# A change to a kernel

A Trainium2 kernel in raw Bass for eight cores. Each change is traced through the code before it is run; then its result is given, and at the end why.

## The inputs

From the reference program:

~~~python
kernel_name = 'mk_adj_ffn_d1_adj_r2_69e2d6'
~~~

The reference program's inputs, by name, type and shape, before any split over the cores:

~~~text
x: float32 [8, 1024, 256]
adj: int32 [8, 1024, 1024]
L0_gnn_attn_w: float32 [3, 512]
L0_gnn_attn_b: float32 [3]
L0_gnn_W1: float32 [3, 256, 1024]
L0_gnn_b1: float32 [3, 1024]
L0_gnn_W2: float32 [3, 1024, 256]
L0_gnn_b2: float32 [3, 256]
L0_gnn_g1: float32 [3, 256]
L0_gnn_beta1: float32 [3, 256]
L0_gnn_g2: float32 [3, 256]
L0_gnn_beta2: float32 [3, 256]
L0_ffn_ln_g: float32 [256]
L0_ffn_ln_b: float32 [256]
L0_ffn_attn_w: float32 [256, 256]
L0_ffn_attn_b: float32 [256]
L0_ffn_gate_w: float32 [8, 256]
L0_ffn_fc1_w: float32 [8, 1024, 256]
L0_ffn_fc1_b: float32 [8, 1024]
L0_ffn_fc2_w: float32 [8, 256, 1024]
L0_ffn_fc2_b: float32 [8, 256]
L0_ffn_next_w: float32 [256, 256]
L0_ffn_next_b: float32 [256]
~~~

## The kernel

This version passes the check below. Parts that the changes do not touch are left out, as marked.

~~~python
from contextlib import ExitStack
import concourse.bass as bass
from concourse import mybir
P = 128
F32 = mybir.dt.float32
BF16 = mybir.dt.bfloat16
F16 = mybir.dt.float16
I32 = mybir.dt.int32
ALU = mybir.AluOpType
ACT = mybir.ActivationFunctionType
CORES = 8
EPS = 1e-5
SLOPE = 0.2
NOT_NBR = 2.0 ** 100
LEAST = -(2.0 ** 120)
W_SCALE, IN_SCALE = 2.0 ** 8, 2.0 ** 4
def adj_ffn_kernel(nc, x, adj, attn_rows, attn_b, w1, w2, bias1, b2_rows, rows, norm_cols, ffn_cols, out_cols,
                   attn_w, next_w, eye, out):
    N, D = x.shape
    NT = N // P
    L = attn_rows.shape[0]
# ... lines 22 to 25 left out
    UR = 4
    U = UR * P
    HALVES = NT // UR
# ... lines 29 to 35 left out
    with ExitStack() as ctx:
        def sb(name, shape, dt=F32):
            return ctx.enter_context(nc.sbuf_tensor(name, shape, dt))
        def sem(name):
            return ctx.enter_context(nc.semaphore(name))
        X = sb("X", [P, NT, D + 1])
        nbr = sb("nbr", [P, NT, N], BF16)
# ... lines 43 to 51 left out
        row_s = sb("row_s", [P, L, 4, D])
        attn_row = sb("attn_row", [P, L, 2, D])
# ... lines 54 to 56 left out
        ident = sb("ident", [P, P])
# ... lines 58 to 63 left out
        attn_bias = sb("attn_bias", [P, L])
        k_dot = sb("k_dot", [P, L, 2])
        neg_sum = sb("neg_sum", [P, L, 2])
        s_raw = sb("s_raw", [P, NT, 2])
# ... lines 68 to 80 left out
        near_sum = sb("near_sum", [P, UR, D + 1])
        factor = sb("factor", [P, UR])
        rden = sb("rden", [P, NT])
        NORMS = 4
        stats = sb("stats", [P, NORMS, NT, 6])
        mv = sb("mv", [P, NORMS, NT, 2])
        var_e = sb("var_e", [P, NORMS, NT])
        rstd = sb("rstd", [P, NORMS, NT])
        shift = sb("shift", [P, NORMS, NT])
        neg_half = sb("neg_half", [P, NT])
        eps_row = sb("eps_row", [P, NT])
        act_tick = sb("act_tick", [P, 1])
# ... lines 93 to 98 stand in the diff
        late = prob_words[:, NT * U:2 * NT * U].rearrange("p (s d u) -> p s d u", d=KD, u=U)
# ... lines 100 to 105 stand in the diff
        agg = [ctx.enter_context(nc.psum_tensor(f"agg{i}", [P, 512], F32)) for i in range(UR)]
        ff = [ctx.enter_context(nc.psum_tensor(f"ff{i}", [P, 512], F32)) for i in range(2)]
        work = [ctx.enter_context(nc.psum_tensor(f"work{i}", [P, 512], F32)) for i in range(2)]
        s_bank = (agg[2], work[1])
        g_bank = (ff[0], work[0])
        h_bank = ff[1]
        near_g_bank, near_h_bank = work[0], agg[0]
        turn_bank = ((agg[2], agg[3]), (agg[0], agg[1]))
        sum_bank = (agg, (ff[0], ff[1], agg[0], agg[1]))
        def hid_bank(u, k):
            if u < GNN:
                return ((work[0], work[1], agg[2], agg[3]), (work[0], agg[0], agg[1], work[1]))[u % HALVES][k % HID_BANKS]
            return ((work[0], work[1], agg[2], agg[3]), (work[0], work[1], agg[0], agg[1]))[u - GNN][k % HID_BANKS]
        def nbr_bank(it):
# ... lines 120 to 126 stand in the diff
        chunk_in = [sem(f"chunk_in{i}") for i in range(W_BUFS)]
        xin_loaded = sem("xin_loaded")
        stored = sem("stored")
        ident_ready = sem("ident_ready")
        norm_consts = sem("norm_consts")
# ... lines 132 to 138 stand in the diff
        nbrt_ready = sem("nbrt_ready")
        var_ready = [sem(f"var_ready{i}") for i in range(NORMS + 1)]
        rstd_ready = [sem(f"rstd_ready{i}") for i in range(NORMS + 1)]
        shift_ready = [sem(f"shift_ready{i}") for i in range(NORMS + 1)]
        START = NORMS
        xn_ready = [sem(f"xn_ready{i}") for i in range(HALVES)]
        s_ready = sem("s_ready")
        s_done = sem("s_done")
        s_copied = sem("s_copied")
        cols_ready = sem("cols_ready")
        guard_ready = sem("guard_ready")
# ... lines 150 to 192 left out
        table_loaded = sem("table_loaded")
        dve_step = sem("dve_step")
# ... lines 195 to 201 left out
        def masks_before(u, t, by_dve):
            by = lambda v, n: sum((i in DVE_MASKS[v]) == by_dve for i in range(n))
            return sum(by(v, NT) for v in range(u)) + by(u, t + 1)
# ... lines 205 to 212 stand in the diff
                s, i = divmod(c, CHUNKS)
                if c >= W_BUFS:
                    sp.wait_ge(w_split, c - W_BUFS + 1)
                if i < W1_CHUNKS:
                    k = W_CHUNK // HID
                    src = w1[s].rearrange("(k p) n -> p k n", p=P)[:, i * k:(i + 1) * k]
                else:
# ... lines 220 to 233 stand in the diff
            for dst, src in ((bias1s[:], bias1), (norm_col[:], norm_cols), (ffn_col[:], ffn_cols), (out_col[:], out_cols),
                             (attn_row[:, 1:L], attn_rows[1:L].partition_broadcast(P)),
                             (attn_ws[:], attn_w.rearrange("(k p) n -> p k n", p=P)),
                             (next_ws[:], next_w.rearrange("(k p) n -> p k n", p=P))):
                sp.dma_start(dst, src).then_inc(consts_in, 16)
# ... lines 239 to 245 stand in the diff
                for i, (a, b) in enumerate(OUT_COLS[f]):
                    for n in range(KD):
                        sp.wait_ge(out_ready, (f + i) * KD + n + 1)
                        sp.dma_start(out[n, :, f * U + a:f * U + b], oT[:, f, n, a:b]).then_inc(stored, 16)
            sp.wait_ge(stored, (1 + HALVES) * KD * 16)
        @block.gpsimd
        def _(pool):
            steps = [0]
            def step(ins):
                steps[0] += 1
                ins.then_inc(pool_step, 1)
                pool.wait_ge(pool_step, steps[0])
            def power(kind, a, b, count):
                which = kind % NORMS
                pool.wait_ge(var_ready[kind], count)
                step(pool.tensor_tensor(var_e[:, which, a:b], mv[:, which, a:b, 1], eps_row[:, a:b], ALU.add))
                pool.tensor_tensor(rstd[:, which, a:b], var_e[:, which, a:b], neg_half[:, a:b], ALU.pow)\
                    .then_inc(rstd_ready[kind], 1)
            def own_edge(it):
                pool.wait_ge(nbr_made, it + 1)
                own = nbr[:, it, it * P:(it + 1) * P]
                pool.tensor_tensor(own, own, off_diag[:], ALU.mult).then_inc(nbr_ready, 1)
            def mask(u, t):
                l, half = divmod(u, HALVES)
# ... lines 270 to 274 left out
                pool.tensor_tensor(prob[:, 1 - half, t], prob[:, 1 - half, t], nbr_t[:, t, half * U:(half + 1) * U], ALU.subtract)\
                    .then_inc(masked, 1)
            def add_b2(u, r):
                l, half = divmod(u, HALVES)
                t = half * UR + r
                pool.wait_ge(turn_done, (u + 1) * KD)
                step(pool.tensor_tensor(h[:, t], h[:, t], row_s[:, l, 0], ALU.mult))
                pool.tensor_tensor(h[:, t], h[:, t], row_s[:, l, 1], ALU.add).then_inc(eb_ready, 1)
            def affine(u, r):
                l, half = divmod(u, HALVES)
                t = half * UR + r
                pool.wait_ge(z_ready, u * UR + r + 1)
                step(pool.tensor_tensor(X[:, t, 0:D], h[:, t], row_s[:, l, 2], ALU.mult))
                pool.tensor_tensor(X[:, t, 0:D], X[:, t, 0:D], row_s[:, l, 3] if l < L - 1 else x_in[:, t], ALU.add)\
                    .then_inc(x_ready, 1)
            pool.memset(neg_half[:], -0.5).then_inc(norm_consts, 1)
# ... lines 291 to 318 stand in the diff
                for r in range(UR):
                    power(0, r, r + 1, A * UR + r + 1)
# ... lines 321 to 331 stand in the diff
                    add_b2(B, r)
                for half in range(HALVES):
                    u, t0 = HALVES * l + half, half * UR
                    if l < L - 1 and half:
                        for do, r in ((power, 0), (mask, 0), (power, 1), (affine, 0), (power, 2), (mask, 1), (power, 3), (mask, 2),
                                      (affine, 1), (affine, 2), (mask, 3), (affine, 3)):
                            if do is power:
                                power(1, t0 + r, t0 + r + 1, u * UR + r + 1)
                            else:
                                do(u if do is affine else u + 1, r)
                    elif half == 0:
                        for r in range(UR + 1):
                            if r < UR:
                                power(1, t0 + r, t0 + r + 1, u * UR + r + 1)
# ... lines 346 to 359 left out
        def _(dve):
# ... lines 361 to 363 left out
            def step(ins):
                steps[0] += 1
                ins.then_inc(dve_step, 1)
                return steps[0]
            def need(n):
                dve.wait_ge(dve_step, n)
            def reduce(in0, in1, op0, op1, start, accum):
                junks[0] += 1
                slot = junks[0] % 2
                if junk_steps[slot]:
                    need(junk_steps[slot])
                n = in0.shape[-1]
                junk_steps[slot] = step(dve.tensor_tensor_reduce(junk[:, slot, 0:n], in0, in1, 1.0, start, op0, op1, accum))
                return junk_steps[slot]
            def ask_rstd(kind, t, src, done=True):
                which = kind % NORMS
                need(step(dve.bn_stats(stats[:, which, t], src)))
                ins = dve.bn_aggr(mv[:, which, t], stats[:, which, t])
                if done:
                    ins.then_inc(var_ready[kind], 1)
            def make_shift(kind, a, b):
# ... lines 385 to 393 stand in the diff
                step(dve.scalar_tensor_tensor(s8[:, a:b], s_ij[:, a:b, 1], 1.0 - SLOPE, zero_row[:, a:b], ALU.mult, ALU.add))
                step(dve.scalar_tensor_tensor(s2[:, a:b], s_ij[:, a:b, 1], SLOPE, zero_row[:, a:b], ALU.mult, ALU.add))
                dve.scalar_tensor_tensor(c8[:, a:b], s_ij[:, a:b, 0], attn_bias[:, l:l + 1], rise_row[:, a:b], ALU.add, ALU.mult)\
                    .then_inc(cols_ready, 1)
# ... lines 398 to 406 stand in the diff
                    need(first_max[it])
                n = reduce(s_row, nbr[:, it, half * U:(half + 1) * U], ALU.subtract, ALU.max,
                           u_half[:, 0, it:it + 1] if half else LEAST, u_half[:, half, it:it + 1])
                if not half:
                    first_max[it] = n
            first_max = [0] * NT
            LATE_ROWS = (range(UR, NT), range(UR + 2, NT), range(UR + 2, NT))
            def make_guard(a, b, um, g, h, done):
                c = c8[:, a:b]
                need(steps[0])
                step(dve.scalar_tensor_tensor(g_part[:, a:b], um, -SLOPE, c, ALU.mult, ALU.add))
                need(step(dve.scalar_tensor_tensor(h_part[:, a:b], um, -1.0, c, ALU.mult, ALU.subtract)))
                step(dve.scalar_tensor_tensor(g, um, -1.0, g_part[:, a:b], ALU.mult, ALU.min))
                dve.scalar_tensor_tensor(h, um, -SLOPE, h_part[:, a:b], ALU.mult, ALU.min).then_inc(done, 1)
            def guard(u):
                a, b = u % HALVES * UR, (u % HALVES + 1) * UR
                dve.wait_ge(cols_ready, u + 1)
                make_guard(a, b, u_half[:, 1, a:b], G[:, a:b], H[:, a:b], guard_ready)
                if u >= HALVES and u % HALVES == 0:
                    need(steps[0])
                    dve.tensor_tensor(G_drop[:], G[:, a:b], near_G[:], ALU.subtract).then_inc(drop_ready, 1)
            def guard_near(l):
                dve.wait_ge(cols_ready, l * HALVES + 1)
                make_guard(0, UR, u_half[:, 0, 0:UR], near_G[:], near_H[:], near_guard)
            def scores(u, t):
                l, half = divmod(u, HALVES)
                bank = g_bank[half]
                if l and half == 0 and t < UR:
                    bank = near_g_bank
                    if t == 0:
                        dve.wait_ge(near_bcast, l)
                        dve.wait_ge(near_h_copied, l)
                        dve.wait_ge(cols_ready, l * HALVES + 1)
                elif t == (UR if l and half == 0 else 0):
                    dve.wait_ge(bcast_done, u + 1)
                    dve.wait_ge(h_copied, u + 1)
                    dve.wait_ge(cols_ready, (l + 1) * HALVES if u else 1)
                if u == 0 and t == UR:
                    dve.wait_ge(cols_ready, HALVES)
                dve.scalar_tensor_tensor(prob[:, 1 - half, t], bank[:, 0:U], s8[:, t:t + 1], H_row[:, half], ALU.add, ALU.max)\
                    .then_inc(t_ready, 1)
                if t in DVE_MASKS[u]:
                    if u < HALVES:
                        dve.wait_ge(nbrt_ready, (half + 1) * UR)
                    dve.wait_ge(t_ready, u * NT + t + 1)
                    dve.tensor_tensor(prob[:, 1 - half, t], prob[:, 1 - half, t], nbr_t[:, t, half * U:(half + 1) * U], ALU.subtract)\
                        .then_inc(dve_masked, 1)
            def first_sums(u, rows):
                l, half = divmod(u, HALVES)
                near = l and half == 0
                done = {}
                for r in rows:
                    dve.wait_ge(agg_done, u * UR + r + 1)
                    if near:
                        dve.wait_ge(near_moved, (l - 1) * UR + r + 1)
# ... lines 462 to 469 stand in the diff
                    if near:
                        need(done[r])
                    done[r] = step(dve.reciprocal(rden[:, tile[r]:tile[r] + 1], sums[r][:, D:D + 1]))
                for r in rows:
                    need(done[r])
                    dve.scalar_tensor_tensor(h[:, tile[r]], sums[r][:, 0:D], rden[:, tile[r]:tile[r] + 1], X[:, tile[r], 0:D],
                                             ALU.mult, ALU.add).then_inc(agg_moved, 1)
                for r in rows:
                    dve.wait_ge(agg_moved, u * UR + r + 1)
                    done[r] = step(dve.bn_stats(stats[:, 0, tile[r]], h[:, tile[r]]))
                for r in rows:
                    need(done[r])
                    dve.bn_aggr(mv[:, 0, tile[r]], stats[:, 0, tile[r]]).then_inc(var_ready[0], 1)
            def first_shift(u, r):
                dve.wait_ge(rstd_ready[0], u * UR + r + 1)
                t = u % HALVES * UR + r
                make_shift(0, t, t + 1)
            def turned_low(u, d):
                l, half = divmod(u, HALVES)
                dve.wait_ge(hT_high, u * KD + d + 1)
                dve.tensor_tensor(inT[:, half, 1, d], turn_bank[half][d][:, 0:U], inT[:, half, 0, d], ALU.subtract).then_inc(hT_low, 1)
            def hidden_low(u, k):
                dve.wait_ge(hid_high, u * KH + k + 1)
                dve.tensor_tensor(hid[:, k, 1], hid_bank(u, k)[:, 0:U], hid[:, k, 0], ALU.subtract).then_inc(hid_low, 1)
            def split_low(c):
                s, i = divmod(c, CHUNKS)
                w, i = divmod(i, W1_CHUNKS)
# ... lines 497 to 499 left out
                dve.scalar_tensor_tensor(low, chunk[:, c % W_BUFS], W_SCALE, high, ALU.mult, ALU.subtract).then_inc(w_split, 1)
            def second_sum(u, r):
                l, half = divmod(u, HALVES)
# ... lines 503 to 508 left out
            def second_stats(u, r):
# ... lines 510 to 516 left out
                dve.bn_aggr(mv[:, 1, t], stats[:, 1, t]).then_inc(var_ready[1], 1)
# ... lines 518 to 521 left out
            def second_shift(u, r):
# ... lines 523 to 526 left out
                dve.wait_ge(rstd_ready[1], u * UR + r + 1)
# ... lines 528 to 531 left out
            def front_stats(f, r):
                dve.wait_ge(x_ready, (GNN - HALVES + f) * UR + r + 1)
                ask_rstd(2, f * UR + r, X[:, f * UR + r, 0:D])
            def front_first(f, r):
                t = f * UR + r
                dve.wait_ge(rstd_ready[2], t + 1)
                dve.tensor_scalar(h[:, t], X[:, t, 0:D], mv[:, 2, t, 0:1], rstd[:, 2, t:t + 1], ALU.subtract, ALU.mult)\
# ... lines 539 to 541 left out
            def front_shift(f, r):
                t = f * UR + r
                dve.wait_ge(rstd_ready[3], t + 1)
                make_shift(3, t, t + 1)
            def front_second(f, r):
                t = f * UR + r
                dve.wait_ge(rstd_ready[3], t + 1)
                dve.tensor_scalar(z2[:, t], h[:, t], mv[:, 3, t, 0:1], rstd[:, 3, t:t + 1], ALU.subtract, ALU.mult)\
                    .then_inc(front_ready, 1)
            def attention_out(f):
                for d in range(KD):
                    dve.wait_ge(attn_done, f * KD + d + 1)
                    dve.wait_ge(front_moved, f * 3 * KD + d + 1)
                    n = step(dve.scalar_tensor_tensor(xfT[:, d], work[d][:, 0:U], ffn_col[:, 2, d:d + 1], xfT[:, d],
                                                      ALU.add, ALU.add))
                    need(n)
                    need(step(dve.tensor_scalar(inT[:, f, 0, d], xfT[:, d], IN_SCALE, None, ALU.mult)))
                    dve.scalar_tensor_tensor(inT[:, f, 1, d], xfT[:, d], IN_SCALE, inT[:, f, 0, d], ALU.mult, ALU.subtract)\
                        .then_inc(xa_split, 1)
            def output(f):
                dve.wait_ge(front_moved, (f + 1) * 3 * KD)
                for i, (a, b) in enumerate(OUT_COLS[f]):
                    for n in range(KD):
                        dve.wait_ge(o_gelu, (f + i) * KD + n + 1)
# ... lines 566 to 571 stand in the diff
                    need(steps[0])
                    step(dve.tensor_tensor(attn_bias[:, 1:L], attn_bias[:, 1:L], k_dot[:, 1:L, 0], ALU.add))
                if part == 1:
                    for i in range(1, L):
                        for w in range(2):
                            step(dve.tensor_tensor(attn_row[:, i, w], attn_row[:, i, w], row_s[:, i - 1, 2], ALU.mult))
                if part == 2:
                    need(steps[0])
                    step(dve.tensor_reduce(neg_sum[:, 1:L], attn_row[:, 1:L], mybir.AxisListType.X, ALU.add))
                if part == 3:
                    need(steps[0])
                    step(dve.tensor_tensor(attn_bias[:, 1:L], attn_bias[:, 1:L], k_dot[:, 1:L, 1], ALU.add))
# ... lines 584 to 590 stand in the diff
                                                   ALU.mult, ALU.subtract)))
                dve.wait_ge(rstd_ready[START], HALVES)
                return dve.scalar_tensor_tensor(s_ij[:, a:b, w], s_mid[:, a:b, w], -1.0, rstd[:, 0, a:b], ALU.mult, ALU.mult)
# ... lines 594 to 605 stand in the diff
                ins.then_inc(var_ready[START], 1)
                if half == 0:
                    dve.wait_ge(attn_row_in, 16)
                    step(dve.tensor_reduce(neg_sum[:, 0:1], attn_row[:, 0:1], mybir.AxisListType.X, ALU.add))
                start_dots(1, half * UR, (half + 1) * UR)
# ... lines 611 to 617 stand in the diff
                chunks = iter(range(*splits(l)))
                if l == 0:
                    for it in range(0, UR, 2):
                        for half in range(HALVES):
                            row_max(l, half, it)
# ... lines 623 to 638 stand in the diff
                    for it in range(UR):
                        row_max(l, 1, it)
                    guard(A)
                    scores(A, UR - 1)
                    row_max(l, 1, UR)
                    scores(A, UR)
                    row_max(l, 1, UR + 1)
                    scores(A, UR + 1)
                    for it in late:
                        row_max(l, 0, it)
                        if it == late[0]:
                            scores(A, UR + 2)
                        row_max(l, 1, it)
                    guard(B)
                    scores(A, UR + 3)
                for t in range(NT):
                    scores(B, t)
                if l == 0:
                    dve.wait_ge(consts_in, 7 * 16)
                    dve.tensor_scalar(norm_col[:], norm_col[:], IN_SCALE, None, ALU.mult).then_inc(cols_scaled, 1)
# ... lines 659 to 756 left out
        @block.scalar
        def _(act):
            tables = [0]
# ... lines 760 to 766 stand in the diff
                act.wait_ge(shift_ready[kind], count)
                act.activation(dst, src, ACT.Identity, scale=rstd[:, which, t:t + 1], bias=shift[:, which, t:t + 1])\
# ... lines 769 to 775 stand in the diff
                act.activation(nbr_t[:, :, it * P:(it + 1) * P], src, ACT.Copy).then_inc(nbrt_ready, 1)
            def copy_s(l, half):
                if l == 0:
                    act.wait_ge(guard_ready, 1)
                else:
                    act.wait_ge(ff_moved, (l * HALVES - 1) * UR + 1)
                act.activation(first_s[:, half], s_bank[half][:, 0:U], ACT.Copy).then_inc(s_copied, 1)
            def copy_h(u):
                act.wait_ge(h_bcast, u + 1)
                if u >= HALVES and u % HALVES == 0:
                    act.wait_ge(t_ready, u * NT + UR)
                act.activation(H_row[:, u % HALVES], h_bank[:, 0:U], ACT.Copy).then_inc(h_copied, 1)
            def copy_near_h(l):
                act.wait_ge(near_h_bcast, l)
                act.activation(H_row[:, 0], near_h_bank[:, 0:U], ACT.Copy).then_inc(near_h_copied, 1)
# ... lines 791 to 793 left out
            def move_near(l, r):
                act.wait_ge(near_agg_done, (l - 1) * UR + r + 1)
                act.activation(near_sum[:, r], agg[r][:, 0:D + 1], ACT.Copy).then_inc(near_moved, 1)
            def exps(u, t):
                by_dve = t in DVE_MASKS[u]
                act.wait_ge(dve_masked if by_dve else masked, masks_before(u, t, by_dve))
                act.activation(prob[:, 1 - u % HALVES, t], prob[:, 1 - u % HALVES, t], ACT.Exp, bias=s2[:, t:t + 1])\
                    .then_inc(probs_ready, 1)
            def first_norm(u, r):
                t = u % HALVES * UR + r
                normalise(0, u * UR + r + 1, h[:, t], h[:, t], t, h_ready)
            def second_norm(u, r):
                t = u % HALVES * UR + r
                normalise(1, u * UR + r + 1, h[:, t], h[:, t], t, z_ready)
            def turned(u):
                l, half = divmod(u, HALVES)
                for d in range(KD):
                    bank = turn_bank[half][d][:, 0:U]
                    act.wait_ge(turn_done, u * KD + d + 1)
                    act.activation(bank, bank, ACT.Identity, scale=norm_col[:, l, 0, d:d + 1], bias=norm_col[:, l, 1, d:d + 1])\
# ... lines 814 to 816 left out
            def gelu(u, k):
# ... lines 818 to 821 left out
                act.activation(bank, bank, ACT.Gelu, bias=bias1s[:, stage, k:k + 1],
                               scale=1.0 / (W_SCALE * IN_SCALE)).then_inc(gelu_done, 1)
            def hidden_high(u, k):
                n = u * KH + k
                act.wait_ge(gelu_done, n + 1)
                act.activation(hid[:, k, 0], hid_bank(u, k)[:, 0:U], ACT.Copy).then_inc(hid_high, 1)
# ... lines 828 to 835 left out
            def split_high(c):
                s, i = divmod(c, CHUNKS)
                w, i = divmod(i, W1_CHUNKS)
                high = (w1s, w2s)[w][:, s % W_SLOTS, 0].rearrange("p k n -> p (k n)")[:, i * W_CHUNK:(i + 1) * W_CHUNK]
                act.wait_ge(chunk_in[c % W_BUFS], (c // W_BUFS + 1) * 16)
                act.activation(high, chunk[:, c % W_BUFS], ACT.Copy, scale=W_SCALE).then_inc(w_high, 1)
            def front_second(f, r):
                t = f * UR + r
                normalise(3, t + 1, z2[:, t], h[:, t], t, front_ready)
            def front_moves(f, a, b):
                for i in range(a, b):
                    which, d = divmod(i, KD)
                    act.wait_ge(front_done, f * 3 * KD + i + 1)
                    if which == 0:
                        act.activation(xfT[:, d], agg[d][:, 0:U], ACT.Copy).then_inc(front_moved, 1)
                    elif which == 1:
                        act.activation(nT[:, d], agg[2 + d][:, 0:U], ACT.Identity, scale=ffn_col[:, 0, d:d + 1],
                                       bias=ffn_col[:, 1, d:d + 1]).then_inc(front_moved, 1)
                    else:
                        act.activation(x1T[:, f, d], agg[d][:, 0:U], ACT.Copy).then_inc(front_moved, 1)
            def expert_out(f, d, i=0):
                a, b = OUT_COLS[f][i]
                act.wait_ge(sums_done, GNN * UR + (f + i) * KD + d + 1)
                act.activation(yT[:, d, a:b], y_bank[i][d][:, 0:b - a], ACT.Identity, scale=1.0 / W_SCALE, bias=out_col[:, f, d:d + 1])\
                    .then_inc(yT_ready, 1)
            def last_gelu(f, i=0):
                a, b = OUT_COLS[f][i]
                for n in range(KD):
# ... lines 864 to 880 stand in the diff
                if l:
# ... lines 882 to 888 stand in the diff
                    exps(A, t)
                    if l and t == UR:
                        for r in range(UR):
# ... lines 892 to 903 stand in the diff
                        split_high(next(chunks))
                table(ACT.Gelu)
                for r in range(UR):
# ... lines 907 to 929 left out
                if l + 1 < L:
# ... lines 931 to 934 left out
                    copy_s(l + 1, 0)
# ... lines 936 to 971 left out
        def _(pe):
            def turn_neighbours(it):
                pe.wait_ge(nbr_ready, it + 1)
                if it == UR - 1 or it > UR:
                    pe.wait_ge(nbrt_ready, it if it > UR else 1)
                bank = nbr_bank(it)[:, :].bitcast(BF16)
                for t in range(NT):
                    ins = pe.transpose(bank[:, t * P:(t + 1) * P], nbr[:, it, t * P:(t + 1) * P], ident16[:])
                ins.then_inc(nbrt_done, 1)
            def s_rows(l, half):
                for r in range(UR):
                    t = half * UR + r
                    pe.wait_ge(s_ready, l * NT + t + 1)
                    ins = pe.transpose(s_bank[half][:, r * P:(r + 1) * P], s_ij[:, t, 1:2].to_broadcast([P, P]), ident[:])
                ins.then_inc(s_done, 1)
            def broadcast(u):
                half = u % HALVES
                pe.wait_ge(guard_ready, u + 1)
# ... lines 990 to 993 left out
                for bank, col, done in ((h_bank, H, h_bcast), (g_bank[half], G, bcast_done)):
                    for r in range(UR):
                        t = half * UR + r
                        ins = pe.transpose(bank[:, r * P:(r + 1) * P], col[:, t:t + 1].to_broadcast([P, P]), ident[:])
                    ins.then_inc(done, 1)
            def broadcast_near(l):
# ... lines 1000 to 1002 left out
                for bank, col, done in ((near_h_bank, near_H, near_h_bcast), (near_g_bank, near_G, near_bcast)):
                    for r in range(UR):
                        ins = pe.transpose(bank[:, r * P:(r + 1) * P], col[:, r:r + 1].to_broadcast([P, P]), ident[:])
                    ins.then_inc(done, 1)
            def aggregate(u, r, t):
                l, half = divmod(u, HALVES)
                if r == 0:
                    pe.wait_ge(probs_ready, u * NT + t + 1)
                    if l == 0:
                        pe.wait_ge(xn_ready[t // UR], t % UR + 1)
                        pe.wait_ge(ones_set, 1)
                    else:
# ... lines 1015 to 1021 stand in the diff
                    pe.wait_ge(hT_low, u * KD)
                if t == 0 and half and r >= 2:
                    pe.wait_ge(agg_moved, (u - 1) * UR + r - 1)
                ins = pe.matmul(sum_bank[half][r][:, 0:D + 1], prob[:, 1 - half, t, r * P:(r + 1) * P], X[:, t, :],
                                start=(t == 0 or bool(near) and t == UR),
                                stop=(t == NT - 1 or bool(near) and t == UR - 1))
                if near and t == UR - 1:
                    ins.then_inc(near_agg_done, 1)
                if t == NT - 1:
                    ins.then_inc(agg_done, 1)
            def turn(u):
                half = u % HALVES
                pe.wait_ge(agg_moved, (u + 1) * UR)
                for d in range(KD):
                    for r in range(UR):
# ... lines 1037 to 1039 left out
                        ins = pe.transpose(turn_bank[half][d][:, r * P:(r + 1) * P], h[:, t, d * P:(d + 1) * P], ident[:])
                    ins.then_inc(turn_done, 1)
            PARTS = ((0, 0), (1, 0), (0, 1))
            def hidden(u, k):
# ... lines 1044 to 1054 left out
                for i, j in PARTS:
                    for d in range(KD):
                        if k == 0 and u < GNN:
                            pe.wait_ge(hT_low if j else hT_high, u * KD + d + 1)
                        ins = pe.matmul(hid_bank(u, k)[:, 0:U], w1s[:, slot, i, d, k * P:(k + 1) * P], inT[:, half, j, d],
                                        start=(d == 0 and i + j == 0), stop=(d == KD - 1 and j == 1))
                ins.then_inc(hid_done, 1)
            FIRST_TWO = ((0, 0, KH - 2), (1, 0, KH - 4), (0, KH - 2, KH), (1, KH - 4, KH))
            def sums(u, r, a=0, b=KH):
                l, half = divmod(u, HALVES)
# ... lines 1065 to 1072 left out
                for k in range(a, b):
                    if r < 2:
                        pe.wait_ge(hid_low, u * KH + k + 1)
                    for i, j in PARTS:
                        ins = pe.matmul(ff[r % 2][:, 0:D], hid[:, k, i, r * P:(r + 1) * P],
                                        w2s[:, slot, j, k], start=(k == 0 and i + j == 0), stop=(k == KH - 1 and j == 1))
                if b == KH:
                    ins.then_inc(sums_done, 1)
            def front_turn(f, a, b):
                pe.wait_ge(front_ready, (f + 1) * UR)
                for i in range(a, b):
                    which, d = divmod(i, KD)
                    if which == 2:
                        pe.wait_ge(front_moved, f * 3 * KD + d + 1)
# ... lines 1087 to 1093 stand in the diff
                for d in range(KD):
                    for c in range(KD):
                        pe.wait_ge(front_moved, f * 3 * KD + KD + c + 1)
                        ins = pe.matmul(work[d][:, 0:U], attn_ws[:, c, d * P:(d + 1) * P], nT[:, c], start=(c == 0), stop=(c == KD - 1))
                    ins.then_inc(attn_done, 1)
            def expert_sums(f, d, i=0, first=0, last=KH):
# ... lines 1100 to 1110 left out
                for k in range(first, last):
                    if i == 0:
                        pe.wait_ge(hid_low, u * KH + k + 1)
                    for j, i_hid in PARTS:
                        ins = pe.matmul(y_bank[i][d][:, 0:b - a], w2s[:, slot, j, k, d * P:(d + 1) * P], hid[:, k, i_hid, a:b],
                                        start=(k == 0 and i_hid + j == 0), stop=(k == KH - 1 and i_hid == 1))
                if last == KH:
                    ins.then_inc(sums_done, 1)
            def last_product(f, i=0):
                a, b = OUT_COLS[f][i]
                for c in range(KD):
                    pe.wait_ge(yT_ready, (f + i) * KD + c + 1)
                    for n in range(KD):
                        if f and c == 0 and i == 0:
                            pe.wait_ge(o_gelu, n + 1)
                        ins = pe.matmul(next_bank[i][n][:, 0:b - a], next_ws[:, c, n * P:(n + 1) * P], yT[:, c, a:b],
# ... lines 1127 to 1133 stand in the diff
            for it in range(UR):
                turn_neighbours(it)
            for l in range(L):
                A, B = HALVES * l, HALVES * l + 1
                if l == 0:
                    broadcast(A)
                    turn_neighbours(UR)
                    turn_neighbours(UR + 1)
                for t in range(NT):
                    for r in range(UR):
                        aggregate(A, r, t)
                    if l and t == 0:
# ... lines 1146 to 1154 stand in the diff
                        for r in pair:
                            aggregate(B, r, t)
                        if pair[0] and t == NT - 4:
# ... lines 1158 to 1198 left out
def kernel(**inputs):
# ... lines 1200 to 1203 left out
    B, N, D = a["x"].shape
    E = a["L0_ffn_fc1_w"].shape[0]
    L = a["L0_gnn_W1"].shape[0]
    HALVES = 2
# ... lines 1208 to 1241 left out
~~~

## The check

Each version is built for the chip and then run in the instruction-level simulator with its race detector on. The run must end, and the outputs must be finite and agree with the reference within bounds. A version can fail by a data race, a semaphore race, a deadlock, NaN or inf, wrong values, a read of memory that it has not written, or a refusal by the build. The simulator fills memory that was never written with NaN and refuses most reads of bytes that still belong to an earlier tile. The race detector takes semaphore waits and drains, with what follows from them, as order. Queue order serves between TensorE's matmuls and transposes, except in the row-tile case below; on another engine it does not order a compute instruction's write after an earlier compute instruction's read, whatever the distance. It also counts as data races, when nothing orders them, two engines on one PSUM bank and 32-partition quadrant, reads included; two matmuls from different row tiles of one tiling mode into one bank and quadrant; and two Pool instructions in which different Q7 cores both read or both write the same 16 partitions, the cores being counted from each operand's start partition. A wait on an engine's compute instruction covers its earlier compute instructions. Most reads of SBUF or PSUM bytes last written under another tensor's name are refused, padding included.

## Change 1, to the kernel above

~~~diff
--- before.py
+++ after.py
@@ -93,6 +93,7 @@
         zero_row = sb("zero_row", [P, NT])
         rise_row = sb("rise_row", [P, NT])
         far_col = sb("far_col", [P, 1])
+        tick_in = sb("tick_in", [P, 1])
         prob_words = prob[:, :, :, :].rearrange("p a t u -> p (a t u)")
         adj_in = prob_words.bitcast(I32).rearrange("p (t n) -> p t n", t=NT)
         hid = prob_words[:, 0:KH * U].bitcast(F16).rearrange("p (k i u) -> p k i u", k=KH, i=2)
@@ -100,6 +101,8 @@
         xfT, nT, x1T = late[:, 0], late[:, 1], late[:, 2:4]
         nbr_words = nbr[:, :, :].rearrange("p t n -> p (t n)").bitcast(F32).rearrange("p (s t d) -> p s t d", s=2, d=D)
         H_row = hT_rest
+        x_raw = h
+        b2_rows_in = near_sum[:, 0:L, 0:D]
         x_in, z2 = nbr_words[:, 0], nbr_words[:, 1]
         nbr_t_words = nbr_t[:, :, :].rearrange("p t n -> p (t n)").bitcast(F32).rearrange("p (s d u) -> p s d u", d=KD, u=U)
         oT, yT = nbr_t_words[:, 0:2], nbr_t_words[:, 2]
@@ -120,7 +123,8 @@
             return (agg[0], agg[1], agg[3], agg[0])[it] if it < UR else work[0]
         x_loaded = [sem(f"x_loaded{i}") for i in range(HALVES)]
         adj_loaded = [sem(f"adj_loaded{i}") for i in range(NT)]
-        attn_in = sem("attn_in")
+        ident_in = sem("ident_in")
+        bias_in = sem("bias_in")
         attn_row_in = sem("attn_row_in")
         rows_in = sem("rows_in")
         consts_in = sem("consts_in")
@@ -132,7 +136,6 @@
         ones_set = sem("ones_set")
         far_set = sem("far_set")
         cols_scaled = sem("cols_scaled")
-        b2_added = sem("b2_added")
         nbr_made = sem("nbr_made")
         nbr_ready = sem("nbr_ready")
         nbrt_done = sem("nbrt_done")
@@ -205,8 +208,8 @@
         OUT_COLS = (((0, U),), ((0, U // 2), (U // 2, U)))
         y_bank = (ff, work)
         next_bank = ((agg[2], agg[3]), (agg[0], agg[1]))
-        def rows_of(tensor, t0, n):
-            return tensor[t0 * P:(t0 + n) * P, :].rearrange("(t p) d -> p t d", p=P)
+        def half_rows(tensor, half):
+            return tensor[half * U:(half + 1) * U, :].rearrange("(p q) d -> p q d", q=UR)
         @block.sync
         def _(sp):
             def load_chunk(c):
@@ -220,14 +223,13 @@
                     k = W_CHUNK // D
                     src = w2[s].rearrange("(k p) n -> p k n", p=P)[:, (i - W1_CHUNKS) * k:(i - W1_CHUNKS + 1) * k]
                 sp.dma_start(chunk[:, c % W_BUFS].rearrange("p (k n) -> p k n", k=k), src).then_inc(chunk_in[c % W_BUFS], 16)
-            sp.dma_start(X[:, 0:UR, 0:D], rows_of(x, 0, UR)).then_inc(x_loaded[0], 16)
+            sp.dma_start(x_raw[:, 0:UR], half_rows(x, 0)).then_inc(x_loaded[0], 16)
             sp.dma_start(attn_row[:, 0:1], attn_rows[0:1].partition_broadcast(P)).then_inc(attn_row_in, 16)
-            sp.dma_start(X[:, UR:NT, 0:D], rows_of(x, UR, UR)).then_inc(x_loaded[1], 16)
-            sp.dma_start(ident[:], eye).then_inc(attn_in, 16)
-            sp.dma_start(attn_bias[:], attn_b.partition_broadcast(P)).then_inc(attn_in, 16)
+            sp.dma_start(x_raw[:, UR:NT], half_rows(x, 1)).then_inc(x_loaded[1], 16)
             for t in range(NT):
-                sp.dma_start(adj_in[:, (t + UR) % NT], adj[t * P:(t + 1) * P, :]).then_inc(adj_loaded[t], 16)
-            for dst, src in ((h[:, 0:L], b2_rows.partition_broadcast(P)), (row_s[:], rows.partition_broadcast(P))):
+                half, q = divmod(t, UR)
+                sp.dma_start(adj_in[:, (t + UR) % NT], half_rows(adj, half)[:, q]).then_inc(adj_loaded[t], 16)
+            for dst, src in ((b2_rows_in, b2_rows.partition_broadcast(P)), (row_s[:], rows.partition_broadcast(P))):
                 sp.dma_start(dst, src).then_inc(rows_in, 16)
             for c in range(CHUNKS):
                 load_chunk(c)
@@ -239,7 +241,8 @@
             for c in range(CHUNKS, (STAGES - 1) * CHUNKS):
                 load_chunk(c)
             sp.wait_ge(guard_ready, GNN)
-            sp.dma_start(x_in, rows_of(x, 0, NT)).then_inc(xin_loaded, 16)
+            for half in range(HALVES):
+                sp.dma_start(x_in[:, half * UR:(half + 1) * UR], half_rows(x, half)).then_inc(xin_loaded, 16)
             for c in range((STAGES - 1) * CHUNKS, STAGES * CHUNKS):
                 load_chunk(c)
             for f in range(HALVES):
@@ -291,28 +294,23 @@
             pool.memset(eps_row[:], EPS).then_inc(norm_consts, 1)
             pool.wait_ge(norm_consts, 2)
             power(START, 0, UR, 1)
-            pool.wait_ge(attn_in, 2 * 16)
+            pool.wait_ge(ident_in, 16)
             pool.tensor_copy(ident16[:], ident[:]).then_inc(ident_ready, 1)
             step(pool.tensor_scalar(off_diag[:], ident[:], -1.0, 1.0, ALU.mult, ALU.add))
             power(START, UR, NT, 2)
             for it in range(UR):
                 own_edge(it)
-            pool.wait_ge(cols_ready, 1)
-            for t in range(UR):
-                pool.tensor_scalar(X[:, t, 0:D], X[:, t, 0:D], mv[:, 0, t, 0:1], rstd[:, 0, t:t + 1], ALU.subtract, ALU.mult)\
-                    .then_inc(xn_ready[0], 1)
-            for it in range(UR, UR + 2):
-                own_edge(it)
-            pool.wait_ge(rows_in, 2 * 16)
-            for i in range(L):
-                ins = pool.tensor_tensor(row_s[:, i, 1], row_s[:, i, 1], h[:, i], ALU.add)
-            ins.then_inc(b2_added, 1)
-            own_edge(UR + 2)
+            pool.wait_ge(rstd_ready[START], HALVES)
+            for t in range(NT):
+                pool.tensor_scalar(X[:, t, 0:D], x_raw[:, t], mv[:, 0, t, 0:1], rstd[:, 0, t:t + 1], ALU.subtract, ALU.mult)\
+                    .then_inc(xn_ready[t // UR], 1)
+                if t in (UR - 1, UR + 2, NT - 1):
+                    own_edge((UR, UR + 1, UR + 2)[(UR - 1, UR + 2, NT - 1).index(t)])
             for l in range(L):
                 A, B = HALVES * l, HALVES * l + 1
                 for t in range(UR if l else 0, NT):
                     mask(A, t)
-                    if l == 0 and t == 1:
+                    if l == 0 and t == 2:
                         own_edge(UR + 3)
                 for t in range(NT):
                     mask(B, t)
@@ -321,11 +319,13 @@
                 for r in range(UR):
                     power(0, UR + r, UR + r + 1, B * UR + r + 1)
                     if l == L - 1 and r % 2:
-                        pool.wait_ge(xin_loaded, 16)
+                        pool.wait_ge(xin_loaded, HALVES * 16)
                         for t in range(UR + 2) if r == 1 else range(UR + 2, NT):
                             step(pool.tensor_tensor(x_in[:, t], x_in[:, t], row_s[:, l, 3], ALU.add))
                 if l == 0:
-                    pool.wait_ge(b2_added, 1)
+                    pool.wait_ge(rows_in, 2 * 16)
+                    for i in range(L):
+                        step(pool.tensor_tensor(row_s[:, i, 1], row_s[:, i, 1], b2_rows_in[:, i], ALU.add))
                 for r in range(UR):
                     add_b2(A, r)
                 for r in range(UR):
@@ -385,9 +385,6 @@
                 which = kind % NORMS
                 dve.scalar_tensor_tensor(shift[:, which, a:b], mv[:, which, a:b, 0], -1.0, rstd[:, which, a:b], ALU.mult, ALU.mult)\
                     .then_inc(shift_ready[kind], 1)
-            def normalise(t):
-                dve.tensor_scalar(X[:, t, 0:D], X[:, t, 0:D], mv[:, 0, t, 0:1], rstd[:, 0, t:t + 1], ALU.subtract, ALU.mult)\
-                    .then_inc(xn_ready[1], 1)
             def columns(l, half):
                 a, b = half * UR, (half + 1) * UR
                 dve.wait_ge(s_ready, l * NT + b)
@@ -398,9 +395,9 @@
             def row_max(l, half, it):
                 if l == 0:
                     dve.wait_ge(nbr_ready, it + 1)
-                copied = it in LATE_ROWS[l] and (l == 0 or half == 0)
+                copied = it in LATE_ROWS[l] and half == 0
                 if copied:
-                    dve.wait_ge(s_copied, l + HALVES if l else half + 1)
+                    dve.wait_ge(s_copied, l + 1)
                 dve.wait_ge(s_done, l * HALVES + half + 1)
                 s_row = first_s[:, half] if copied else s_bank[half][:, 0:U]
                 if half:
@@ -462,8 +459,6 @@
                         dve.wait_ge(factor_ready, l)
                         done[r] = step(dve.scalar_tensor_tensor(near_sum[:, r], near_sum[:, r], factor[:, r:r + 1],
                                                                 sum_bank[half][r][:, 0:D + 1], ALU.mult, ALU.add))
-                if u == 0:
-                    dve.wait_ge(b2_added, 1)
                 sums = [near_sum[:, r] if near else sum_bank[half][r] for r in range(UR)]
                 tile = [half * UR + r for r in range(UR)]
                 for r in rows:
@@ -566,6 +561,7 @@
                         dve.tensor_tensor(oT[:, f, n, a:b], oT[:, f, n, a:b], x1T[:, f, n, a:b], ALU.add).then_inc(out_ready, 1)
             def score_rows(part):
                 if part == 0:
+                    dve.wait_ge(rows_in, 2 * 16)
                     for i in range(1, L):
                         for w in range(2):
                             reduce(row_s[:, i - 1, 3], attn_row[:, i, w], ALU.mult, ALU.add, 0.0, k_dot[:, i, w:w + 1])
@@ -584,7 +580,7 @@
                     need(step(dve.tensor_scalar(neg_sum[:, 1:L], neg_sum[:, 1:L], -1.0, None, ALU.mult)))
             def start_dots(w, a, b):
                 for t in range(a, b):
-                    reduce(X[:, t, 0:D], attn_row[:, 0, w], ALU.mult, ALU.add, 0.0, s_raw[:, t, w:w + 1])
+                    reduce(x_raw[:, t], attn_row[:, 0, w], ALU.mult, ALU.add, 0.0, s_raw[:, t, w:w + 1])
             def start_scores(w, a, b):
                 need(steps[0])
                 need(step(dve.scalar_tensor_tensor(s_mid[:, a:b, w], mv[:, 0, a:b, 0], neg_sum[:, 0, w:w + 1], s_raw[:, a:b, w],
@@ -594,12 +590,13 @@
             dve.memset(X[:, :, D:D + 1], 1.0).then_inc(ones_set, 1)
             step(dve.memset(zero_row[:], 0.0))
             step(dve.memset(rise_row[:], 1.0 - SLOPE))
+            dve.memset(tick_in[:], 0.0).then_inc(far_set, 1)
             dve.memset(far_col[:], NOT_NBR).then_inc(far_set, 1)
             for half in range(HALVES):
                 tiles = range(half * UR, (half + 1) * UR)
                 dve.wait_ge(x_loaded[half], 16)
                 for t in tiles:
-                    step(dve.bn_stats(stats[:, 0, t], X[:, t, 0:D]))
+                    step(dve.bn_stats(stats[:, 0, t], x_raw[:, t]))
                 need(steps[0])
                 for t in tiles:
                     ins = dve.bn_aggr(mv[:, 0, t], stats[:, 0, t])
@@ -611,7 +608,7 @@
             start_scores(1, 0, NT).then_inc(s_ready, NT)
             start_dots(0, 0, UR)
             need(step(start_scores(0, 0, UR)))
-            dve.wait_ge(attn_in, 2 * 16)
+            dve.wait_ge(bias_in, 16)
             columns(0, 0)
             for l in range(L):
                 A, B = HALVES * l, HALVES * l + 1
@@ -623,16 +620,16 @@
                             row_max(l, half, it + 1)
                     guard(A)
                     start_dots(0, UR, NT)
-                    scores(A, 0)
                     need(step(start_scores(0, UR, NT)))
                     columns(0, 1)
-                    for t in range(1, NT):
+                    scores(A, 0)
+                    scores(A, 1)
+                    for t in range(2, NT):
                         scores(A, t)
-                        if t <= UR:
-                            normalise(UR + t - 1)
-                            for it in (UR + (t - 1) // 2 * 2, UR + (t - 1) // 2 * 2 + 1):
-                                row_max(l, (t - 1) % 2, it)
-                        if t == UR:
+                        if t < UR + 2:
+                            for half in range(HALVES):
+                                row_max(l, half, UR + t - 2)
+                        if t == UR + 1:
                             guard(B)
                 else:
                     late = LATE_ROWS[l]
@@ -760,7 +757,7 @@
             def table(function):
                 if tables[0]:
                     act.wait_ge(table_loaded, tables[0])
-                act.activation(act_tick[:], ident[:, 0:1], function).then_inc(table_loaded, 1)
+                act.activation(act_tick[:], tick_in[:], function).then_inc(table_loaded, 1)
                 tables[0] += 1
             def normalise(kind, count, dst, src, t, done):
                 which = kind % NORMS
@@ -769,7 +766,9 @@
                     .then_inc(done, 1)
             def neighbours(it):
                 act.wait_ge(adj_loaded[it], 16)
-                act.activation(nbr[:, it], adj_in[:, (it + UR) % NT], ACT.Relu, scale=-NOT_NBR, bias=far_col[:, 0:1]).then_inc(nbr_made, 1)
+                src = adj_in[:, (it + UR) % NT].rearrange("p (h x q) -> p h q x", h=HALVES, q=UR)
+                dst = nbr[:, it].rearrange("p (h q x) -> p h q x", h=HALVES, q=UR)
+                act.activation(dst, src, ACT.Relu, scale=-NOT_NBR, bias=far_col[:, 0:1]).then_inc(nbr_made, 1)
             def neighbours_turned(it):
                 act.wait_ge(nbrt_done, it + 1)
                 src = nbr_bank(it)[:, :].bitcast(BF16).rearrange("p (t n) -> p t n", n=P)
@@ -864,17 +863,17 @@
                     act.wait_ge(next_done, (f + i) * KD + n + 1)
                     act.activation(oT[:, f, n, a:b], next_bank[i][n][:, 0:b - a], ACT.Gelu, bias=out_col[:, HALVES, n:n + 1])\
                         .then_inc(o_gelu, 1)
-            act.wait_ge(attn_in, 2 * 16)
+            act.dma_start(ident[:], eye).then_inc(ident_in, 16)
+            act.dma_start(attn_bias[:], attn_b.partition_broadcast(P)).then_inc(bias_in, 16)
+            act.wait_ge(far_set, 2)
             table(ACT.Exp)
-            act.wait_ge(far_set, 1)
             for it in range(UR):
                 neighbours(it)
             for it in range(UR):
                 neighbours_turned(it)
             for it in range(2):
                 neighbours(UR + it)
-            for half in range(HALVES):
-                copy_s(0, half)
+            copy_s(0, 0)
             for l in range(L):
                 A, B = HALVES * l, HALVES * l + 1
                 chunks = iter(range(*splits(l)))
@@ -882,7 +881,7 @@
                     make_factor(l)
                 copy_h(A)
                 if l == 0:
-                    neighbours_turned(UR)
+                    neighbours(UR + 2)
                 else:
                     exps(A, UR - 1)
                 for t in range(UR if l else 0, NT):
@@ -892,12 +891,12 @@
                             move_near(l, r)
                     if l and UR < t:
                         split_high(next(chunks))
-                    if t == (UR, NT - 2, NT - 2)[l]:
+                    if t == (NT - 2, NT - 2, NT - 2)[l]:
                         copy_h(B)
-                    if l == 0 and t < 2:
-                        neighbours(UR + 2 + t)
-                    if l == 0 and t < UR - 1:
-                        neighbours_turned(UR + 1 + t)
+                    if l == 0 and t == 1:
+                        neighbours(UR + 3)
+                    if l == 0 and t < UR:
+                        neighbours_turned(UR + t)
                 for t in range(NT):
                     exps(B, t)
                     if l == 0 and t % 2:
@@ -1015,7 +1014,7 @@
                         pe.wait_ge(x_ready, (l - 1) * NT + t + 1)
                 near = l and half == 0
                 if half == t == 0 and agg[r] is s_bank[0]:
-                    pe.wait_ge(s_copied, l + HALVES if l else 1)
+                    pe.wait_ge(s_copied, l + 1)
                 if near and t == UR:
                     pe.wait_ge(near_moved, (l - 1) * UR + r + 1)
                 if t == 0 and half == 0 and l:
@@ -1087,7 +1086,8 @@
                     for r in range(UR):
                         t = f * UR + r
                         src = (h[:, t], z2[:, t], X[:, t, 0:D])[which]
-                        ins = pe.transpose(agg[d + 2 * (which == 1)][:, r * P:(r + 1) * P], src[:, d * P:(d + 1) * P], ident[:])
+                        dst = agg[d + 2 * (which == 1)][:, 0:U].rearrange("p (x q) -> p q x", q=UR)[:, r]
+                        ins = pe.transpose(dst, src[:, d * P:(d + 1) * P], ident[:])
                     ins.then_inc(front_done, 1)
             def attention(f):
                 pe.wait_ge(hid_low, (GNN + f) * KH)
@@ -1127,7 +1127,7 @@
                                         start=(c == 0), stop=(c == KD - 1))
                         if c == KD - 1:
                             ins.then_inc(next_done, 1)
-            pe.wait_ge(attn_in, 2 * 16)
+            pe.wait_ge(ident_in, 16)
             for half in range(HALVES):
                 s_rows(0, half)
             pe.wait_ge(ident_ready, 1)
@@ -1146,9 +1146,9 @@
                         s_rows(l, 1)
                     if l and t == 2:
                         broadcast(A)
-                    if l == 0 and t < 2:
-                        turn_neighbours(UR + 2 + t)
-                    if t == (UR - 1, NT - 3, NT - 3)[l]:
+                    if l == 0 and t in (1, 2):
+                        turn_neighbours(UR + 1 + t)
+                    if t == (NT - 3, NT - 3, NT - 3)[l]:
                         broadcast(B)
                 for pair in ((0, 1), (2, 3)):
                     for t in range(NT):
~~~

### Trace

**Step 1. Hunks in order.**
- New `tick_in` [P,1]. `x_raw = h`; `b2_rows_in` is a view of `near_sum`.
- `attn_in` is split into `ident_in` and `bias_in`; `b2_added` goes.
- `half_rows` puts row half·512 + 4p + q at tile half·4+q, partition p. It serves x, adj and the second x load (`xin_loaded` now reaches 32).
- Pool normalises all eight tiles from `x_raw` into `X`, with own_edge(4..7) moved. The b2 addition moves to before `add_b2`.
- DVE loses `normalise`; `row_max` copies only half 0; `score_rows` gains a `rows_in` wait; l=0 scores are reordered.
- ACT issues two DMAs, waits `far_set` 2, permutes adjacency columns, drops `copy_s(0, 1)`, and moves neighbours, turned and copy_h(B).
- PE: `s_copied` counts, strided `front_turn`, moved turn_neighbours and broadcast(B).

**Step 2. Is the row permutation consistent?** Adjacency tile t gets rows half·512+4p+q through `half_rows(adj, half)[:, q]`. Columns: `"p (h x q) -> p h q x"` with h=2, q=4, x=128 takes column 512h+4x+q to position 512h+128q+x. That is tile 4h+q, element x, the same map as x. For column 5: h=0, x=1, q=1, so position 129. For column 1023: h=1, x=127, q=3, so 1023. The self edge of a node stays on the diagonal of block `it`, where `own_edge` multiplies by `off_diag`. Source and destination have one partition dim and three free dims, with equal shapes [128,2,4,128].

**Step 3. Is the order undone before the output?** `front_turn` writes `agg[..][:, 0:U].rearrange("p (x q) -> p q x", q=UR)[:, r]`: tile r, partition x goes to column 4x+r, the true row within the half. All three sources (`h`, `z2`, `X`) go through it, so `xfT`, `nT` and `x1T` agree, and `out[n, :, f * U + a:...]` stores true order. `x_in` is loaded with the same map before being added to X. The transposes are fp32, so the PSUM page's pairing of 1- and 2-byte elements does not touch the stepped output. Each writes 128 columns inside one bank, and nothing accumulates there.

**Step 4. x_raw in h: who overwrites it?** Readers are DVE bn_stats and start_dots, and Pool's tensor_scalar. The first writer is `first_sums(0, ...)`, after `agg_done`. PE reaches t=7 of A only after `xn_ready[1]` 4, so every Pool read is over. DVE's own reads are steps; `start_scores` does `need(steps[0])` before going on. The old b2 rows no longer share h, so the dropped `b2_added` wait had nothing left to guard in `first_sums`.

**Step 5. mv and rstd, slot 0.** START % 4 is 0, shared with kind 0. Pool waits `rstd_ready[START]` 2, both from its own power calls, and those waited `var_ready[START]`, whose increment sits on the last bn_aggr of each half. The first rewriting of `mv[:, 0]` follows `agg_done`, hence the Pool reads. Pool's rewriting of `rstd[:, 0]` waits `var_ready[0]`, which follows from the same chain, so the write after read is ordered even on Pool. `X` column D is set by DVE, columns 0..D-1 by Pool; PE waits for both.

**Step 6. b2 rows in near_sum.** Destination is [P,L,D] at pitch D+1, L=3 within UR=4. Pool waits `rows_in` 32, then adds each row with `step`, before `add_b2`. ACT's `move_near` first writes near_sum in layer 1, behind `x_ready`, which Pool gives after these adds. Could DVE's `score_rows` meet the writes to `row_s[:, i, 1]`? It reads entries 3 and 2 only, disjoint bytes.

**Step 7. Start-up semaphores.** `far_set` gets one increment from tick_in's memset, one from far_col's; ACT waits 2, so both are written. `ident_in` 16: Pool and PE wait for it. `bias_in` 16: DVE waits before `columns(0, 0)`. `table` now reads tick_in, so ACT needs no ident. Each of these two DMAs has its own semaphore, and no partial count can be mistaken.

**Step 8. s_copied and the work[1] read.** Copies count 1 after layer 0, 2 for l=1, 3 for l=2; `l + 1` matches on both DVE and PE. `copy_s(0, 0)` reads agg[2] after `guard_ready` 1, and DVE's direct reads of agg[2] precede that guard. Late half-0 rows use `first_s`. Late half-1 rows read work[1] directly: l=0 turns use work[0] for it ≥ 4, aggregation A uses agg[0..3], and hidden(A) needs `agg_moved`, given by DVE later. No bank meeting appears.

**Step 9. Does the l=0 handshake lock?**
- Pool: edges 0..3; X tiles 0..3, edge 4; tiles 4..6, edge 5; tile 7, edge 6. Edge 6 needs `nbr_made` 7.
- ACT gives that with `neighbours(UR + 2)`, just after `copy_h(A)`, which needs guard A, which needs edges 0..3 only. This closes.
- ACT t=0: exps(A,0), turned(4). PE turn 4 needs `nbr_ready` 5, turn 5 needs `nbrt_ready` 5; met.
- ACT t=1: exps, neighbours(7), turned(5). Pool: masks 1 and 2, then edge 7, needing `nbr_made` 8; met.
- ACT t=2: turned(6), against PE turn 6 after aggregate t=1 (`probs_ready` 2, `nbrt_ready` 6). ACT t=3: exps(A,3), turned(7), against PE turn 7 after t=2.
- DVE: row_max 4 at t=2 through row_max 7 at t=5, the last needing edge 7, which waits on nothing past scores(A,2). Then guard(B).
- PE broadcast(B) after t=5; ACT copy_h(B) after exps(A,6). No cycle.

**Step 10. Overwriting adjacency and work[0].** Adjacency tiles 0..3 lie in prob[:,1], read before guard A, while scores(A) write there. Tiles 4..7 lie in prob[:,0]; scores(B) come after row_max 7, hence after `nbr_made` 8. Broadcast(B) writes work[0], which turned(7) reads. Lines 990 to 993 are left out, but aggregate t=5 has waited `probs_ready` 6, and exps(A,5) follows turned(7), issued at t=3. ff[1] was read by copy_h(A), earlier still.

**Step 11. Second x load.** Two DMAs of 16 give 32; Pool waits `HALVES * 16`. The destinations are disjoint halves, issued after the same `guard_ready` GNN wait.

**Step 12. Weighing.** No fault was met. The riskiest new access is Pool's read of `x_raw` while DVE will later write h; `pe.wait_ge(xn_ready[t // UR], t % UR + 1)` ahead of `agg_done` closes it. Next is broadcast(B) into work[0], closed by the `probs_ready` wait. The remaining doubt lies in unprinted lines. The forecast is a pass.

Verdict before the run: it passes the check (chance of passing: 87 in 100).

### Result

The version passed the check. It also gave the right result on a Trainium2 chip.

## Why change 1 passed

A near version failed with a data race:

~~~text
PsumBankConflict: PSUM bank conflict (core 0): DVE READ(agg2) and the earlier Activation READ(agg2) both use PSUM bank 2, partitions 0-31, and nothing orders them: the earlier instruction is Activation instruction #8 and engine DVE is only synchronized with Activation instructions through #4.
Prior Instruction I-2161 : ACT Activation wait:S[s_done]>=1 out=[dt.float32@first_s_set:[[1024, 128], [1, 512]]] in=[dt.float32@agg2_set:[[512, 128], [1, 512]], 0, 1, 0] func=ActivationFunctionType.Copy  update:S[s_copied]++1
[cut]
~~~

From that version to this one:

~~~diff
--- before.py
+++ after.py
@@ -776,5 +776,5 @@
             def copy_s(l, half):
                 if l == 0:
-                    act.wait_ge(s_done, half + 1)
+                    act.wait_ge(guard_ready, 1)
                 else:
                     act.wait_ge(ff_moved, (l * HALVES - 1) * UR + 1)
@@ -870,9 +870,9 @@
             for it in range(UR):
                 neighbours(it)
-            copy_s(0, 0)
             for it in range(UR):
                 neighbours_turned(it)
             for it in range(2):
                 neighbours(UR + it)
+            copy_s(0, 0)
             for l in range(L):
                 A, B = HALVES * l, HALVES * l + 1
~~~

The easiest place to break is the bank `agg[2]`, which is `s_bank[0]`. In layer 0, DVE's `row_max` reads it directly for tiles 0 to 3, while ACT's `copy_s(0, 0)` reads it into `first_s`. The check statement counts two engines on one PSUM bank and quadrant as a race, reads included. The PSUM page of the Trainium skill also reports read against read colliding on trn2.

In the near version `copy_s` waited only `act.wait_ge(s_done, half + 1)`. That orders ACT after PE's transposes, not against DVE. The message shows this copy (`wait:S[s_done]>=1`, update `s_copied`) and an unordered DVE read of `agg2`. That read is one of the direct `row_max` reads of tiles 0 to 3: from tile 4 on DVE waits for `s_copied`, and the sums read the bank only after `agg_done`, which PE gives after its own wait for `s_copied`.

In the passing version the copy waits `act.wait_ge(guard_ready, 1)`. That increment is on the last instruction of `guard(A)`, after all the direct reads of tiles 0 to 3, and a wait on an engine's compute instruction covers its earlier compute instructions. From tile 4 on, half 0 is `copied`: DVE waits for `s_copied` and reads `first_s`. PE rewrites `agg[2]` only after `pe.wait_ge(s_copied, l + 1)`. Calling the copy after `neighbours_turned(0..3)` and the two further `neighbours` keeps the later wait from holding those up; the near order with the new wait is not run.

The trace in hindsight. The forecast was right. Step 8 decided it: "DVE's direct reads of agg[2] precede that guard" is the order whose loss gave the near version's race. Step 9 does not name this copy, but its facts show that the copy closes no cycle: `guard(A)` needs edges 0 to 3 only, and ACT makes those tiles before the copy. Recounted: column 5 to position 129, `s_copied` 1, 2, 3, `xin_loaded` 32, `nbrt_ready` 5, 6, 7 for turns 5, 6, 7. Step 8 rests partly on left-out lines; step 10 names its own, those before `broadcast`'s loop. The result settles both for the simulator, and the chip gave the right result in its run.

To carry over. When a copy out of a PSUM bank is moved or rewaited, list every engine that reads that bank directly and find a semaphore that orders the copy after or before each of those reads; a wait on the bank's producer does not order two readers.
